# Reissue order of the input and residual loads in the middle of the hand-written schedule

A Trainium2 kernel in Tile, reviewed for correctness before it was run.

## The reference

~~~python
import numpy as np
import jax
import jax.numpy as jnp
def _softmax(x, axis=-1):
    return jax.nn.softmax(x, axis=axis)
def _gelu(x):
    return jax.nn.gelu(x, approximate=True)
def _silu(x):
    return jax.nn.silu(x)
def _sigmoid(x):
    return jax.nn.sigmoid(x)
def _layernorm(x, axis=-1, eps=1e-05):
    m = jnp.mean(x, axis=axis, keepdims=True)
    v = jnp.var(x, axis=axis, keepdims=True)
    return (x - m) / jnp.sqrt(v + eps)
def _scatter_add(tgt, idx, src, axis=0):
    return tgt.at[idx].add(src)
def _segment_sum(src, seg, n):
    return jax.ops.segment_sum(src, seg, n)
kernel_name = 'mk_cond_resid_d1_seqx_r2_4806c4'
def setup_inputs(seed: int=0):
    np.random.seed(seed)
    _w = jnp.asarray
    def _rec_inputs():
        import jax
        import jax.numpy as jnp
        _rk = jax.random.key(seed)
        x = 0.000341 + 1 * jax.random.normal(jax.random.fold_in(_rk, 1), (4, 1024, 512), jnp.float32)
        _lenS = 1024 - jax.random.randint(jax.random.fold_in(_rk, 7), (4,), 0, max(1, 1024 // 4) + 1, jnp.int32)
        _lenS2 = 1024 - jax.random.randint(jax.random.fold_in(_rk, 8), (4,), 0, max(1, 1024 // 4) + 1, jnp.int32)
        cond_512 = -0.003599 + 1.01223 * jax.random.normal(jax.random.fold_in(_rk, 11), (4, 256), jnp.float32)
        return (x, cond_512)
    x, cond_512 = _rec_inputs()
    def _L0_cond_setup():
        import jax, jax.numpy as jnp
        import numpy as np
        B, L, D = (8, 1024, 512)
        key = jax.random.key(seed)
        k0, k1, k2, k3 = jax.random.split(key, 4)
        hidden0 = jax.random.normal(k0, (B, D // 2), dtype=jnp.float32)
        hidden1 = jax.random.normal(k1, (B, D // 2), dtype=jnp.float32)
        x = jax.random.normal(k2, (B, L, D), dtype=jnp.float32)
        W = jax.random.normal(k3, (3 * D, D), dtype=jnp.float32) * (1.0 / np.sqrt(3 * D))
        b = jnp.zeros((D,), dtype=jnp.float32)
        return {'hidden0': hidden0, 'hidden1': hidden1, 'x': x, 'W': W, 'b': b}
    _L0_cond_all = _L0_cond_setup()
    _L0_cond_in = {k: v for k, v in _L0_cond_all.items() if k in ('W', 'b')}
    del _L0_cond_all
    return {'x': x, 'cond_512': cond_512, 'L0_cond_W': _L0_cond_in['W'], 'L0_cond_b': _L0_cond_in['b']}
def reference(x, cond_512, L0_cond_W, L0_cond_b):
    import jax
    import jax.numpy as jnp
    def _L0_cond_ref(hidden0, hidden1, x, W, b):
        import jax, jax.numpy as jnp
        import numpy as np
        B, L, D = (8, 1024, 512)
        hidden = jnp.concatenate([hidden0, hidden1], axis=-1)
        x_mean = jnp.mean(x, axis=1, keepdims=True)
        ones_L = jnp.ones((1, L, 1), dtype=x.dtype)
        fused = jnp.concatenate([x, x_mean * ones_L, hidden[:, None, :] * ones_L], axis=-1)
        relation = jax.nn.relu(jnp.einsum('bld,do->blo', fused, W) + b)
        return relation
    x = x + _L0_cond_ref(cond_512, cond_512, x, L0_cond_W, L0_cond_b)
    return x
_drawn_inputs = setup_inputs
def setup_inputs(seed=0):
    import zlib
    import numpy as np
    out = dict(_drawn_inputs(seed))
    spreads = {'L0_cond_b': (0.0, 0.1)}
    factors = {}
    for name, (base, spread) in spreads.items():
        noise = np.random.default_rng([zlib.crc32(name.encode()), seed]).standard_normal(out[name].shape)
        drawn = base * np.exp(spread * noise) if base else spread * noise
        out[name] = jnp.asarray(drawn.astype(out[name].dtype))
    for name, factor in factors.items():
        out[name] = (out[name] * factor).astype(out[name].dtype)
    return out
~~~

## The kernel before

This version passed the check below.

~~~python
from contextlib import ExitStack
import concourse.bass as bass
import concourse.tile as tile
from concourse import mybir
from concourse._compat import with_exitstack
from concourse.masks import make_identity
F32 = mybir.dt.float32
F32R = mybir.dt.float32r
BF16 = mybir.dt.bfloat16
AF = mybir.ActivationFunctionType
ALU = mybir.AluOpType
AX = mybir.AxisListType
PSUM = bass.MemoryType.PSUM
WAYS = "KKKKKKKKKKKKBBBBBBBBBBBBBBBBIIII"
ORDER = """
W0@a fill X0.0 X0.1 W1 fill relu fill W2 fill W3 fill Z2.0 Z2.2 y0.0@d y0.1@a y0.2@p fill T0.0 T0.1 h0.0 T0.2 T0.3
fill wh0r@d h0.1 wh0l@d p0.0.0 wl0r@p l0.0@d h0.2 wl0l@p y1.0@d y1.1@a p0.0.1 h0.3 l0.1@d T1.0 T1.1 T1.2 T1.3 wh1@d
h1.0 p0.0.2 l1.0@d h1.1 p0.1.0 p1.0.0 Z2.1 h1.2 p0.1.1 l0.2@d l0.3@d wl1@p p1.0.2 l1.1@d h1.3 p1.0.1 Z2.3 p1.1.0 wh2@a
l1.2@d p1.1.1 p0.2.0 wl2@p l1.3@d Z3.0 p1.2.0 p0.2.1 wh3@a Z3.2 p1.2.1 p0.1.2 p1.1.2 wl3@d Z3.1 p0.3.0 p1.3.0 p0.3.1
p1.3.1 Z3.3 p0.2.2 p1.2.2 T2.0 h2.0 T2.3 p0.3.2 p1.3.2 h2.3 l2.0@d T2.1 l2.3@p h2.1 T2.2 l2.1@d h2.2 l2.2@d Z4.0 Z4.2
Z4.1 Z4.3 C V B p2.0 p3.0 p2.3 p3.3 K0@a T3.0 h3.0 p2.1 p3.1 T3.3 h3.3 K1@a l3.0@d T3.1 l3.3@p h3.1 p2.2 p3.2 T3.2
l3.1@d h3.2 l3.2@d Z5.0 Z5.2 Z5.1 Z5.3 p4.0 p4.3 p5.0 K2@d t3 M1 p5.3 M0 t2 T4.0 h4.0 T4.3 p4.1 l4.0@d h4.3 T4.1 p5.1
l4.3@p h4.1 T4.2 M2 p4.2 M3 l4.1@d h4.2 p5.2 l4.2@d K3@d ac0@p Z6.0 t0 p6.0 t1 Z6.2 ac1@d g0.0 p6.3 p7.0 d0.0 Z6.1
g0.1 p7.3 d0.1 g1.0 p6.1 K4@a Z6.3 T5.1 T5.3 d1.0 T5.2 K5@a Z7.0 T5.0 as0 to0 g1.1 h5.1 p7.1 Z7.2 m0.0 g2.0 l5.1@p
m0.1 p6.2 Z7.1 h5.2 m0.2 p7.2 m0.3 h5.3 Z7.3 Z8.0 Z8.2 Z8.1 Z8.3 X0.2 X1.0 K6@a p8.1 l5.3@p l5.2@d h5.0 p10.1 f0 d1.1
p9.1 fa0 p10.3 l5.0@d vh0 d2.0 p8.2 g2.1 vl0 p11.2 K7@a T6.3 d2.1 p11.3 T6.2 h6.3 p8.0 T6.0 l6.3@p T6.1 Z9.0 pb0 p10.0
bc0@a h6.0 p10.2 b1@p h6.1 l6.0@d p9.3 h6.2 b2@d p9.0 as1 to1 p9.2 r1@a l6.1@p l6.2@d p12.3 r2@a m1.0 K9@a p8.3 F1@p
S1 Z9.2 X1.1 Z9.1 Z9.3 T7.3 p11.0 T7.1 h7.3 p12.2 b0@p m1.1 h7.1 p12.0 T7.2 K8@a p12.1 b3@p g3.0 T7.0 Z10.0 p11.1
K10@a m1.2 h7.2 d3.0 p13.1 m1.3 h7.0 p14.0 l7.0@d f1 b4@p p13.3 r0@a l7.2@d p14.1 r3@a T8.2 l7.3@p p15.0 fa1 p13.0
T8.0 vh1 F2@p S2 Z10.2 p15.1 K11@a vl1 p13.2 F0@d S0 Z10.1 b6@p p15.2 T8.3 pb1 l7.1@p p14.3 bc1@a as2 p14.2 K13 F3@p
r6@a p16.0 K12 h8.3 p15.3 K14 h8.2 l8.3@p T8.1 p17.0 b5@d h8.1 p19.3 b9@p h8.0 p17.3 r4@a l8.0@d p19.2 to2 g3.1 l8.2@d
F4@p S4 Z10.3 S3 X3.0 p16.2 r5@a m2.0 p18.3 K15 b8@p p18.2 m2.1 p16.3 d3.1 m2.2 p19.0 m2.3 p18.1 F5@p S5 X2.0 X2.1
T9.0 p16.1 f2 fa2 p20.3 b11@p T9.3 p17.2 vh2 h9.0 vl2 p17.1 F6@p S6 X5.0 X3.1 X4.0 h9.3 T9.2 p19.1 l8.1@d b7@p p20.0
pb2 p18.0 bc2@a l9.3@p h9.2 p20.2 K17 r7@a p20.1 K16 as3 F7@p S7 X4.1 X7.0 X6.1 X5.1 p22.2 T9.1 l9.0@d p21.3 h9.1
T10.0 r8@a p21.1 l9.1@p K19 r11@a p22.1 r9@a l9.2@d b10@p p22.0 r14@a K18 p21.2 r13@a T10.1 h10.0 p24.2 F13@p S13
T10.2 h10.1 p24.1 T10.3 h10.2 F8@p F9@d S9 S8 X6.0 p21.0 r15@a p24.0 r10@a F11@p S11 X7.1 K20 h10.3 p22.3 K21 r17@a
p23.1 to3 r21@a p23.0 F10@p S10 m3.0 r18@a p23.3 r20@a m3.1 p26.1 l10.3@p m3.2 p25.0 K22 F21@p S21 p23.2 m3.3 r22@a
p26.2 F15@p S15 f3 p24.3 r12@a fa3 p27.3 F17@p S17 K23 vh3 p25.1 r16@a vl3 p25.2 r19@a F16@p S16 r23@a p26.0 l10.0@d
p25.3 F19@p S19 pb3 p26.3 bc3@a F12@p S12 P28 p27.1 K25 p27.2 l10.2@d P30 F18@p p28.2 F14@d S14 S18 r25@a p30.2
l10.1@p K26 p28.0 F25@d S25 P31l p27.0 F23@p S23 r26@a p30.0 K24 p31.2l F26@p K27 p31.0l r24@a p31.1l P29 p31.3l F20@p
p30.3 P31r F31l S31l S26 F22@d S22 S20 p29.1 p28.1 r27@d p29.0 F24@d S24 F27@p p28.3 p29.3 F28 S28 S27 p30.1 p29.2 F30
S30 p31.1r F29 S29 p31.0r p31.3r p31.2r F31r S31r
""".split()
@with_exitstack
def kernel_body(
    ctx: ExitStack,
    tc: tile.TileContext,
    x: bass.AP,
    cond: bass.AP,
    W: bass.AP,
    b: bass.AP,
    out: bass.AP,
):
    nc = tc.nc
    B, L, D = x.shape
    H = cond.shape[1]
    P, Q, NQ = 128, 32, 4
    J = D // P
    KH = H // P
    NK = L // P
    NT = B * NK
    LAST = NT - 1
    HALF = D // 2
    S_BUFS, O_BANKS, Z_BUFS, X_SLOTS, PARKS = 14, 5, 3, 6, 12
    E = 4
    UNITS = [(0, 1), (1, 1), (2, 2), (4, 2), (6, 2)] + [(t, 4) for t in range(8, NT, 4)]
    BY_PE = (0, 1)
    Y_PARTS = {0: [(0, 1), (1, 1), (2, 2)], 1: [(0, 2), (2, 2)]}
    X_SLOT = [2, 3, 4, 5, 0, 1, 2, 3]
    X_PARTS = {0: [(0, 1), (1, 1), (2, 2)]}
    W_SLOT, COND_SLOT = 0, 1
    big = ctx.enter_context(tc.tile_pool(name="big", bufs=1))
    banks = ctx.enter_context(tc.tile_pool(name="banks", bufs=1, space=PSUM))
    ctx.enter_context(tc.manual_schedule())
    def sb(name, shape, dtype=F32):
        return big.tile(shape, dtype, name=name)
    xs = [sb(f"x{i}", [P, 4, D]) for i in range(X_SLOTS)]
    zs = [sb(f"z{i}", [P, 4 * NQ, P]) for i in range(Z_BUFS)]
    w_hi = sb("w_hi", [P, J, D], F32R)
    w_lo = sb("w_lo", [P, J, D], F32R)
    w_mean = sb("w_mean", [P, J, D])
    his = [sb(f"hi{i}", [P, D], F32R) for i in range(S_BUFS)]
    los = [sb(f"lo{i}", [P, D], F32R) for i in range(S_BUFS)]
    parks = [sb(f"o{i}", [P, D]) for i in range(PARKS)]
    biases = [sb(f"bias{r}", [P, D]) for r in range(B)]
    wc = sb("wc", [P, KH, D])
    turned = [sb(f"xT{i}", [P, D]) for i in range(2)]
    terms = [sb(f"term{i}", [P, D]) for i in range(2)]
    conds = [sb(f"cond{i}", [P, D]) for i in range(2)]
    fold = sb("fold", [P // 2, D])
    v_acc = sb("v_acc", [P, D], F32R)
    b_sb = sb("b_sb", [P, D])
    c_sb = biases[B - 1][:Q, :H]
    ones = sb("ones", [P, P], F32R)
    warm = sb("warm", [P, P], BF16)
    cT = sb("cT", [P, KH, Q])
    sums = sb("sums", [P, B, J, 5])
    tot = sb("tot", [P, B, J])
    pre = sb("pre", [P, J, 2])
    one = sb("one", [P, 1])
    ident = terms[1][:, :P]
    ps_o = [banks.tile([P, D], F32, name=f"po{i}") for i in range(O_BANKS)]
    ps_x = [banks.tile([P, D], F32, name=f"px{i}") for i in range(2)]
    acc = banks.tile([P, D], F32, name="acc")
    nc_of = {"d": nc.vector, "a": nc.scalar, "p": nc.gpsimd}
    xv = x.rearrange("r (k p) d -> r p k d", p=P)
    ov = out.rearrange("r (k p) d -> r p k d", p=P)
    zv = x.rearrange("r (n t) (i d) -> r i t n d", t=Q, i=NQ)
    Wv = W.rearrange("(s q j e) o -> s j q e o", s=3, j=J, e=E)
    nc.vector.memset(warm, 0.0)
    nc.vector.memset(one, 1.0)
    nc.vector.memset(c_sb, 0.0)
    nc.vector.memset(sums, 0.0)
    make_identity(nc, ident)
    nc.gpsimd.memset(b_sb, 0.0)
    nc.gpsimd.memset(ones.bitcast(F32), 1.0)
    def fill():
        nc.tensor.matmul(
            ps_o[2], lhsT=warm, rhs=warm.rearrange("p (o d) -> p o d", o=1).to_broadcast([P, 4, P]),
            start=True, stop=True,
        )
    tasks = {}
    def task(name):
        def put(f):
            assert name not in tasks, name
            tasks[name] = f
        return put
    def dma(e, **kw):
        (nc.scalar if e == "a" else nc.sync).dma_start(**kw)
    def x_tile(t):
        return xs[X_SLOT[t // 4]][:, t % 4, :]
    unit_of = [u for u, (_, n) in enumerate(UNITS) for _ in range(n)]
    row_units = [[u for u, (t, _) in enumerate(UNITS) if t // NK == r] for r in range(B)]
    place, used = {}, 0
    for u, (t0, n) in enumerate(UNITS):
        for j in range(J):
            place[u, j] = (used + j * n // 4) % S_BUFS, j * n % 4 * P
        used += n
    def z_of(u):
        t0, n = UNITS[u]
        return zs[(t0 // 4 - 1) % Z_BUFS][:, t0 % 4 * NQ : (t0 % 4 + n) * NQ]
    @task("relu")
    def _(e):
        nc.scalar.activation(one, one, AF.Relu)
    for u, (t0, n) in enumerate(UNITS):
        r, k0 = divmod(t0, NK)
        if u in BY_PE:
            continue
        z = z_of(u)
        for i in range(NQ):
            @task(f"Z{u}.{i}")
            def _(e, z=z, r=r, i=i, k0=k0, n=n):
                dma(e, out=z[i * Q : (i + 1) * Q], in_=zv[r, i, :, k0 * NQ : (k0 + n) * NQ, :])
    for j in range(J):
        @task(f"W{j}")
        def _(e, j=j):
            dma(e, out=xs[W_SLOT][:, j], in_=Wv[0, j])
        @task(f"M{j}")
        def _(e, j=j):
            dma(e, out=w_mean[:, j], in_=Wv[1, j])
    @task("V")
    def _(e):
        dma(
            e, out=xs[COND_SLOT].rearrange("p (s k) o -> p s k o", s=2),
            in_=W[2 * D : 3 * D].rearrange("(s p k) o -> p s k o", p=P, k=KH),
        )
    @task("C")
    def _(e):
        dma(e, out=c_sb[:B], in_=cond)
    @task("B")
    def _(e):
        dma(e, out=b_sb[0:1, :], in_=b.rearrange("(o d) -> o d", o=1))
    for g in range(NT // 4):
        for h, (i, n) in enumerate(X_PARTS.get(g, [(0, 2), (2, 2)])):
            @task(f"X{g}.{h}")
            def _(e, g=g, i=i, n=n):
                r, k = divmod(4 * g + i, NK)
                dma(e, out=xs[X_SLOT[g]][:, i : i + n], in_=xv[r, :, k : k + n, :])
    for j in range(J):
        for h, d in (("", slice(0, D)), ("l", slice(0, HALF)), ("r", slice(HALF, D))):
            @task(f"wh{j}{h}")
            def _(e, j=j, d=d):
                src, dst = xs[W_SLOT][:, j, d], w_hi[:, j, d]
                if e == "a":
                    nc.scalar.activation(dst, src, AF.Copy)
                else:
                    nc_of[e].tensor_copy(dst, src)
            @task(f"wl{j}{h}")
            def _(e, j=j, d=d):
                nc_of[e].tensor_tensor(w_lo[:, j, d], xs[W_SLOT][:, j, d], w_hi[:, j, d].bitcast(F32), ALU.subtract)
    def gathered(t):
        return parks[PARKS - 1 - t]
    for t in range(sum(UNITS[u][1] for u in BY_PE)):
        for h, (j0, n) in enumerate(Y_PARTS.get(t, [(0, J)])):
            @task(f"y{t}.{h}")
            def _(e, t=t, j0=j0, n=n):
                dst = gathered(t).rearrange("p (j a e) -> p j a e", j=J, e=E)[:, j0 : j0 + n]
                src = x_tile(t).rearrange("p (a j e) -> p j a e", j=J, e=E)[:, j0 : j0 + n]
                if e == "a":
                    nc.scalar.activation(dst, src, AF.Copy)
                else:
                    nc_of[e].tensor_copy(dst, src)
    for u, (t0, n) in enumerate(UNITS):
        r = t0 // NK
        s = row_units[r].index(u)
        for j in range(J):
            buf, col = place[u, j]
            m = n * P
            if u == 0:
                xT = ((ps_x[0], ps_x[1], ps_o[4], ps_o[4])[j])[:, j % 2 * m : (j % 2 + 1) * m]
            elif u in BY_PE:
                xT = (acc, ps_o[3], ps_x[0], ps_x[1])[j][:, :m]
            else:
                xT = (turned if j % 2 else ps_x)[j // 2][:, :m]
            @task(f"T{u}.{j}")
            def _(e, u=u, j=j, t0=t0, n=n, xT=xT):
                if u in BY_PE:
                    for i in range(n):
                        v = gathered(t0 + i)[:, j * P : (j + 1) * P]
                        nc.tensor.transpose(xT[:, i * P : (i + 1) * P], v, ident)
                    return
                nc.vector.transpose(
                    xT.rearrange("p (n q e) -> p n q e", q=Q // E, e=E),
                    z_of(u).rearrange("p n (q j e) -> p n j q e", j=J, e=E)[:, :, j],
                )
            @task(f"h{u}.{j}")
            def _(e, r=r, j=j, s=s, xT=xT, buf=buf, col=col, m=m):
                nc.scalar.activation(
                    his[buf][:, col : col + m], xT, AF.Copy, accum_out=sums[:, r, j, s : s + 1]
                )
            @task(f"l{u}.{j}")
            def _(e, xT=xT, buf=buf, col=col, m=m):
                nc_of[e].tensor_tensor(
                    los[buf][:, col : col + m], xT, his[buf][:, col : col + m].bitcast(F32), ALU.subtract
                )
    for q in range(NQ):
        @task(f"t{q}")
        def _(e, q=q):
            nc.vector.transpose(
                cT[q * Q : (q + 1) * Q],
                c_sb.rearrange("r (q a k) -> r q k a", q=NQ, k=KH)[:, q],
            )
    for k in range(KH):
        @task(f"ac{k}")
        def _(e, k=k):
            nc_of[e].tensor_tensor(wc[:, k], xs[COND_SLOT][:, k], xs[COND_SLOT][:, KH + k], ALU.add)
    for r in range(B):
        for k in range(KH):
            @task(f"g{r}.{k}")
            def _(e, r=r, k=k):
                nc.scalar.activation(terms[k], wc[:, k], AF.Copy, scale=cT[:, k, r : r + 1])
            @task(f"d{r}.{k}")
            def _(e, r=r, k=k):
                nc.gpsimd.tensor_tensor(conds[r % 2], conds[r % 2] if k else b_sb, terms[k], ALU.add)
        @task(f"to{r}")
        def _(e, r=r, n=len(row_units[r])):
            on = nc_of[e or "p"]
            add, v = on.tensor_tensor, sums[:, r]
            if n == 5:
                add(pre, v[:, :, :2], v[:, :, 2:4], ALU.add)
                add(pre[:, :, 0], pre[:, :, 0], v[:, :, 4], ALU.add)
                v = pre
            add(tot[:, r], v[:, :, 0], v[:, :, 1], ALU.add)
            on.tensor_scalar(tot[:, r], tot[:, r], 1.0 / L, None, ALU.mult)
        @task(f"as{r}")
        def _(e, r=r):
            nc.scalar.activation(acc, conds[r % 2], AF.Copy)
        for j in range(J):
            @task(f"m{r}.{j}")
            def _(e, r=r, j=j):
                nc.vector.scalar_tensor_tensor(
                    acc, w_mean[:, j, :], tot[:, r, j : j + 1], acc, ALU.mult, ALU.add
                )
        low, high = slice(0, P // 2), slice(P // 2, P)
        @task(f"f{r}")
        def _(e, low=low, high=high):
            nc.scalar.activation(fold, acc[high], AF.Copy)
        @task(f"fa{r}")
        def _(e, low=low):
            nc.vector.tensor_tensor(acc[low], acc[low], fold, ALU.add)
        @task(f"vh{r}")
        def _(e, low=low):
            nc.scalar.activation(v_acc[low], acc[low], AF.Copy)
        @task(f"vl{r}")
        def _(e, low=low, high=high):
            nc.vector.tensor_tensor(v_acc[high], acc[low], v_acc[low].bitcast(F32), ALU.subtract)
        @task(f"pb{r}")
        def _(e):
            nc.tensor.matmul(acc, lhsT=ones, rhs=v_acc, start=True, stop=True)
        @task(f"bc{r}")
        def _(e, r=r):
            nc.scalar.activation(biases[r], acc, AF.Copy)
    done = []
    def bank(t, h=0):
        return ps_o[(t + h) % O_BANKS]
    def product(t, j, n, h=None):
        u = unit_of[t]
        buf, col = place[u, j]
        a = (his, los, his)[n][buf]
        col += (t - UNITS[u][0]) * P
        m = (w_hi, w_hi, w_lo)[n][:, j]
        v = bank(t, h or 0)
        if h is not None:
            m, v = m[:, h * HALF : (h + 1) * HALF], v[:, :HALF]
        key = (t, h)
        nc.tensor.matmul(
            v, lhsT=a[:, col : col + P], rhs=m, start=WAYS[t] != "I" and key not in done,
            stop=done.count(key) == 3 * J - 1, skip_group_check=True,
        )
        done.append(key)
    for t in range(NT):
        for j in range(J):
            for n in range(3):
                @task(f"p{t}.{j}.{n}")
                def _(e, t=t, j=j, n=n):
                    product(t, j, n)
            @task(f"p{t}.{j}")
            def _(e, t=t, j=j):
                for n in range(3):
                    product(t, j, n)
            for h in range(2):
                @task(f"p{t}.{j}{'lr'[h]}")
                def _(e, t=t, j=j, h=h):
                    for n in range(3):
                        product(t, j, n, h)
    park_of = {t: i % PARKS for i, t in enumerate(t for t in range(NT) if WAYS[t] != "I")}
    for t in range(NT):
        r, k = divmod(t, NK)
        if t == LAST:
            for h in range(2):
                d = slice(h * HALF, (h + 1) * HALF)
                @task(f"P{t}{'lr'[h]}")
                def _(e, t=t, r=r, h=h, d=d):
                    nc.scalar.activation(bank(t, h)[:, :HALF], biases[r][:, d], AF.Copy)
                @task(f"F{t}{'lr'[h]}")
                def _(e, t=t, h=h, d=d):
                    nc.vector.scalar_tensor_tensor(
                        x_tile(t)[:, d], bank(t, h)[:, :HALF], 0.0, x_tile(t)[:, d], ALU.max, ALU.add
                    )
                @task(f"S{t}{'lr'[h]}")
                def _(e, t=t, r=r, k=k, d=d):
                    dma(e, out=ov[r, :, k, d], in_=x_tile(t)[:, d])
            continue
        @task(f"S{t}")
        def _(e, t=t, r=r, k=k):
            dma(e, out=ov[r, :, k, :], in_=x_tile(t))
        if WAYS[t] == "I":
            @task(f"P{t}")
            def _(e, t=t, r=r):
                nc.scalar.activation(bank(t), biases[r], AF.Copy)
            @task(f"F{t}")
            def _(e, t=t):
                nc.vector.scalar_tensor_tensor(x_tile(t), bank(t), 0.0, x_tile(t), ALU.max, ALU.add)
            continue
        o = parks[park_of[t]]
        if WAYS[t] == "K":
            @task(f"K{t}")
            def _(e, t=t, o=o):
                if e == "d":
                    nc.vector.tensor_copy(o, bank(t))
                else:
                    nc.scalar.activation(o, bank(t), AF.Copy)
            @task(f"b{t}")
            def _(e, o=o, r=r):
                nc_of[e].tensor_tensor(o, o, biases[r], ALU.add)
        else:
            @task(f"K{t}")
            def _(e, t=t, o=o, r=r):
                nc.vector.tensor_tensor(o, bank(t), biases[r], ALU.add)
        @task(f"r{t}")
        def _(e, o=o):
            if e == "d":
                nc.vector.tensor_scalar(o, o, 0.0, None, ALU.max)
            else:
                nc.scalar.activation(o, o, AF.Relu)
        @task(f"F{t}")
        def _(e, t=t, o=o):
            if e == "g":
                nc.vector.scalar_tensor_tensor(x_tile(t), o, 0.0, x_tile(t), ALU.max, ALU.add)
            else:
                nc_of[e].tensor_tensor(x_tile(t), o, x_tile(t), ALU.add)
    for name in ORDER:
        if name == "fill":
            fill()
            continue
        name, _, engine = name.partition("@")
        tasks.pop(name)(engine)
_INS = ["x", "cond_512", "L0_cond_W", "L0_cond_b"]
_OUTS = [((4, 1024, 512), "float32")]
def kernel(**inputs):
    import numpy as _np
    import concourse.bacc as _bacc
    import concourse.tile as _tile
    from concourse import mybir as _mybir
    from concourse.bass_utils import run_bass_kernel_spmd as _run
    nc = _bacc.Bacc("TRN2", target_bir_lowering=False, num_devices=1)
    arrays, args = {}, []
    for name in _INS:
        a = _np.ascontiguousarray(inputs[name])
        arrays[f"in_{name}_dram"] = a
        args.append(nc.dram_tensor(f"in_{name}_dram", a.shape, _mybir.dt.from_np(a.dtype), kind="ExternalInput").ap())
    for i, (shape, dtype) in enumerate(_OUTS):
        dt = _mybir.dt.from_np(_np.dtype(dtype))
        args.append(nc.dram_tensor(f"out_{i}_dram", shape, dt, kind="ExternalOutput").ap())
    with _tile.TileContext(nc) as tc:
        kernel_body(tc, *args)
    r = _run(nc, [arrays], core_ids=[0])
    return r.results[0]["out_0_dram"]
~~~

## The change

The change reworks the middle of `ORDER` so that the loads feeding the final residual add are spread among the `Z` loads and the stores instead of being bunched late. Row-1 groups such as `X2.0` and `X3.0` move up between the `Z9` parts, and `X2.1` and `X3.1` go beside the `Z10` parts. `X5.0` and the `X4` pair follow the first stores. The arithmetic, the buffers and the engine of each compute task stay as they were, so the result is meant to be unchanged while the load queue stays evenly filled.

~~~diff
--- before.py
+++ after.py
@@ -22,25 +22,25 @@
 l3.1@d h3.2 l3.2@d Z5.0 Z5.2 Z5.1 Z5.3 p4.0 p4.3 p5.0 K2@d t3 M1 p5.3 M0 t2 T4.0 h4.0 T4.3 p4.1 l4.0@d h4.3 T4.1 p5.1
 l4.3@p h4.1 T4.2 M2 p4.2 M3 l4.1@d h4.2 p5.2 l4.2@d K3@d ac0@p Z6.0 t0 p6.0 t1 Z6.2 ac1@d g0.0 p6.3 p7.0 d0.0 Z6.1
 g0.1 p7.3 d0.1 g1.0 p6.1 K4@a Z6.3 T5.1 T5.3 d1.0 T5.2 K5@a Z7.0 T5.0 as0 to0 g1.1 h5.1 p7.1 Z7.2 m0.0 g2.0 l5.1@p
 m0.1 p6.2 Z7.1 h5.2 m0.2 p7.2 m0.3 h5.3 Z7.3 Z8.0 Z8.2 Z8.1 Z8.3 X0.2 X1.0 K6@a p8.1 l5.3@p l5.2@d h5.0 p10.1 f0 d1.1
-p9.1 fa0 p10.3 l5.0@d vh0 d2.0 p8.2 g2.1 vl0 p11.2 K7@a T6.3 d2.1 p11.3 T6.2 h6.3 p8.0 T6.0 l6.3@p T6.1 Z9.0 pb0 p10.0
-bc0@a h6.0 p10.2 b1@p h6.1 l6.0@d p9.3 h6.2 b2@d p9.0 as1 to1 p9.2 r1@a l6.1@p l6.2@d p12.3 r2@a m1.0 K9@a p8.3 F1@p
-S1 Z9.2 X1.1 Z9.1 Z9.3 T7.3 p11.0 T7.1 h7.3 p12.2 b0@p m1.1 h7.1 p12.0 T7.2 K8@a p12.1 b3@p g3.0 T7.0 Z10.0 p11.1
-K10@a m1.2 h7.2 d3.0 p13.1 m1.3 h7.0 p14.0 l7.0@d f1 b4@p p13.3 r0@a l7.2@d p14.1 r3@a T8.2 l7.3@p p15.0 fa1 p13.0
-T8.0 vh1 F2@p S2 Z10.2 p15.1 K11@a vl1 p13.2 F0@d S0 Z10.1 b6@p p15.2 T8.3 pb1 l7.1@p p14.3 bc1@a as2 p14.2 K13 F3@p
+p9.1 fa0 p10.3 l5.0@d vh0 d2.0 p8.2 g2.1 vl0 p11.2 K7@a T6.3 d2.1 p11.3 T6.2 h6.3 p8.0 T6.0 l6.3@p T6.1 Z9.0 X2.0 Z9.2
+pb0 p10.0 bc0@a h6.0 p10.2 b1@p h6.1 l6.0@d p9.3 h6.2 b2@d p9.0 as1 to1 p9.2 r1@a l6.1@p l6.2@d p12.3 r2@a m1.0 K9@a
+p8.3 F1@p S1 Z9.1 X3.0 Z9.3 T7.3 p11.0 T7.1 h7.3 p12.2 b0@p m1.1 h7.1 p12.0 T7.2 K8@a p12.1 b3@p g3.0 T7.0 p11.1 K10@a
+m1.2 h7.2 d3.0 p13.1 m1.3 h7.0 p14.0 l7.0@d f1 b4@p p13.3 r0@a l7.2@d p14.1 r3@a T8.2 l7.3@p p15.0 fa1 p13.0 T8.0 vh1
+F2@p S2 Z10.0 X2.1 Z10.2 p15.1 K11@a vl1 p13.2 F0@d S0 Z10.1 b6@p p15.2 T8.3 pb1 l7.1@p p14.3 bc1@a as2 p14.2 K13 F3@p
 r6@a p16.0 K12 h8.3 p15.3 K14 h8.2 l8.3@p T8.1 p17.0 b5@d h8.1 p19.3 b9@p h8.0 p17.3 r4@a l8.0@d p19.2 to2 g3.1 l8.2@d
-F4@p S4 Z10.3 S3 X3.0 p16.2 r5@a m2.0 p18.3 K15 b8@p p18.2 m2.1 p16.3 d3.1 m2.2 p19.0 m2.3 p18.1 F5@p S5 X2.0 X2.1
-T9.0 p16.1 f2 fa2 p20.3 b11@p T9.3 p17.2 vh2 h9.0 vl2 p17.1 F6@p S6 X5.0 X3.1 X4.0 h9.3 T9.2 p19.1 l8.1@d b7@p p20.0
-pb2 p18.0 bc2@a l9.3@p h9.2 p20.2 K17 r7@a p20.1 K16 as3 F7@p S7 X4.1 X7.0 X6.1 X5.1 p22.2 T9.1 l9.0@d p21.3 h9.1
-T10.0 r8@a p21.1 l9.1@p K19 r11@a p22.1 r9@a l9.2@d b10@p p22.0 r14@a K18 p21.2 r13@a T10.1 h10.0 p24.2 F13@p S13
-T10.2 h10.1 p24.1 T10.3 h10.2 F8@p F9@d S9 S8 X6.0 p21.0 r15@a p24.0 r10@a F11@p S11 X7.1 K20 h10.3 p22.3 K21 r17@a
-p23.1 to3 r21@a p23.0 F10@p S10 m3.0 r18@a p23.3 r20@a m3.1 p26.1 l10.3@p m3.2 p25.0 K22 F21@p S21 p23.2 m3.3 r22@a
-p26.2 F15@p S15 f3 p24.3 r12@a fa3 p27.3 F17@p S17 K23 vh3 p25.1 r16@a vl3 p25.2 r19@a F16@p S16 r23@a p26.0 l10.0@d
-p25.3 F19@p S19 pb3 p26.3 bc3@a F12@p S12 P28 p27.1 K25 p27.2 l10.2@d P30 F18@p p28.2 F14@d S14 S18 r25@a p30.2
-l10.1@p K26 p28.0 F25@d S25 P31l p27.0 F23@p S23 r26@a p30.0 K24 p31.2l F26@p K27 p31.0l r24@a p31.1l P29 p31.3l F20@p
-p30.3 P31r F31l S31l S26 F22@d S22 S20 p29.1 p28.1 r27@d p29.0 F24@d S24 F27@p p28.3 p29.3 F28 S28 S27 p30.1 p29.2 F30
-S30 p31.1r F29 S29 p31.0r p31.3r p31.2r F31r S31r
+F4@p S4 Z10.3 X3.1 S3 p16.2 r5@a m2.0 p18.3 K15 b8@p p18.2 m2.1 p16.3 d3.1 m2.2 p19.0 m2.3 p18.1 F5@p S5 X5.0 T9.0
+p16.1 f2 fa2 p20.3 b11@p T9.3 p17.2 vh2 h9.0 vl2 p17.1 F6@p S6 X4.0 X4.1 h9.3 T9.2 p19.1 l8.1@d b7@p p20.0 pb2 p18.0
+bc2@a l9.3@p h9.2 p20.2 K17 r7@a p20.1 K16 as3 F7@p S7 X7.0 X6.1 X5.1 p22.2 T9.1 l9.0@d p21.3 h9.1 T10.0 r8@a p21.1
+l9.1@p K19 r11@a p22.1 r9@a l9.2@d b10@p p22.0 r14@a K18 p21.2 r13@a T10.1 h10.0 p24.2 F13@p S13 T10.2 h10.1 p24.1
+T10.3 h10.2 F8@p F9@d S9 S8 X6.0 p21.0 r15@a p24.0 r10@a F11@p S11 X7.1 K20 h10.3 p22.3 K21 r17@a p23.1 to3 r21@a
+p23.0 F10@p S10 m3.0 r18@a p23.3 r20@a m3.1 p26.1 l10.3@p m3.2 p25.0 K22 F21@p S21 p23.2 m3.3 r22@a p26.2 F15@p S15 f3
+p24.3 r12@a fa3 p27.3 F17@p S17 K23 vh3 p25.1 r16@a vl3 p25.2 r19@a F16@p S16 r23@a p26.0 l10.0@d p25.3 F19@p S19 pb3
+p26.3 bc3@a F12@p S12 P28 p27.1 K25 p27.2 l10.2@d P30 F18@p p28.2 F14@d S14 S18 r25@a p30.2 l10.1@p K26 p28.0 F25@d
+S25 P31l p27.0 F23@p S23 r26@a p30.0 K24 p31.2l F26@p K27 p31.0l r24@a p31.1l P29 p31.3l F20@p p30.3 P31r F31l S31l
+S26 F22@d S22 S20 p29.1 p28.1 r27@d p29.0 F24@d S24 F27@p p28.3 p29.3 F28 S28 S27 p30.1 p29.2 F30 S30 p31.1r F29 S29
+p31.0r p31.3r p31.2r F31r S31r
 """.split()
 @with_exitstack
 def kernel_body(
     ctx: ExitStack,
~~~

## The check

The check is the build for the chip, then a run in the instruction-level simulator with its race detector on. The run must end, and the outputs must be finite and agree with the reference within bounds. The ways it can end:

A. it passes
B. a data race: two accesses to the same memory (SBUF, PSUM or DRAM) that nothing orders, a PSUM bank conflict among them
C. a semaphore race: a wait that different increments can meet, or an increment or clear that is not ordered with a wait and can change what the wait sees
D. deadlock or hang: instructions wait on each other for ever, whether the build finds the cycle, the simulator stops, or the run times out
E. NaN or inf turns up in an output or on the way
F. wrong values: finite, but they differ from the reference by more than the check allows
G. a read of memory that was never written or still holds another tile's data, or an access out of bounds
H. the build refuses the kernel: no space, an operand or instruction that the hardware rules do not allow, or a check of the builder such as low-precision accumulation
I. the chip stops the program with an error

## The review, before the run

Only `ORDER` changes. Each name runs once through `tasks.pop(name)(engine)`. A missing or repeated name can therefore matter as much as a wrong position. A repeated name would raise a KeyError, but nothing checks that `tasks` is empty at the end. It cannot be empty in any case, because `p{t}.{j}`, `p{t}.{j}.{n}` and the `l`/`r` variants are alternatives.

**Transposing loads.** `Z9.*` writes `zs[(24//4-1)%3] = zs[2]`, last read by `T6.*`. All four `T6` tasks precede `Z9.0`. `Z10.*` writes `zs[0]`, last read by `T7.*`, and all four precede the new place of `Z10.0`. All eight parts are present. Safe.

**Reused x slots.** `X_SLOT = [2, 3, 4, 5, 0, 1, 2, 3]`.
- `X4.0` and `X4.1` overwrite slot 0, the W staging. The last reader, `wl3@d`, is far earlier.
- `X5.0` and `X5.1` overwrite slot 1, the condition weights. `ac0` and `ac1` are earlier.
- `X6.0` overwrites tiles 0 and 1 after `S0` and `S1`. `X6.1` overwrites tiles 2 and 3 after `S2` and `S3`.
- `X7.0` overwrites tiles 4 and 5 after `S4` and `S5`. `X7.1` follows `S6` and `S7`.
- Slots 4 and 5 (`X2`, `X3`) are first uses, so moving them early is free.

Tile derives the semaphores from these accesses in program order, so no write-after-read hazard is left open.

**Completeness of the residual loads.** The loop defines three parts for group 0 and two for each of groups 1 to 7, which makes 17.
- The old list had `X0.0 X0.1 X0.2 X1.0 X1.1 X2.0 X2.1 X3.0 X3.1 X4.0 X4.1 X5.0 X5.1 X6.0 X6.1 X7.0 X7.1`, all 17.
- The new list has `X0.0 X0.1`, `X0.2 X1.0`, `X2.0`, `X3.0`, `X2.1`, `X3.1`, `X5.0`, `X4.0 X4.1`, `X7.0 X6.1 X5.1`, `X6.0`, `X7.1`, which is 16.
- `X1.1` is gone. Its old place, `S1 Z9.2 X1.1 Z9.1 Z9.3`, is now `S1 Z9.1 X3.0 Z9.3`.

**What `X1.1` supplied.** With `g=1, i=2, n=2` it fills `xs[3][:, 2:4]` with row 0, k = 6 and 7, that is `x_tile(6)` and `x_tile(7)`. `X_PARTS` overrides only group 0, so `X1.0` still loads just `xs[3][:, 0:2]`.

No other task writes those bytes early. W stages in slot 0, the condition weights in slot 1, and the `Z` loads go to `zs`. The only other load into `xs[3][:, 2:4]` is `X7.1`, which comes after `S7`.

**Who reads it.** `WAYS[6]` and `WAYS[7]` are `K`, so `F6@p` and `F7@p` run `nc_of[e].tensor_tensor(x_tile(t), o, x_tile(t), ALU.add)`. GpSimd reads 512 floats on each of 128 partitions that nothing has written. `S6` and `S7` then send the sums to output rows 768 to 1023 of batch 0. The simulator holds NaN there, so the sum would be NaN if the read is let through. The other operand, `parks[6]` or `parks[7]`, is sound: `K6@a`, `b6@p` and `r6@a` all precede `F6`, and tile 7 is the same.

**Other residual tiles.** Tiles 0–5 and 8–31 each have their load before their `F` task.

**PSUM, numerics, deadlock.** The order of `p`, `K`, `P`, `h`, `l` and the bias tasks is unchanged relative to one another. Banks, start flags and the hi/lo split are therefore as in the passing version. Moving loads adds no backward dependency, since every wait points to an earlier name in the list. The build has no shape or space change to refuse.

The place that deserves least trust is the first residual add of tile 6. The remaining doubt is whether the fault is reported as an unwritten read or as the NaN it yields.

A 2%, B 1%, C 0%, D 1%, E 32%, F 1%, G 62%, H 1%, I 0%.

Forecast: G

## The result

The version read memory that it had not written, or went out of bounds.

~~~text
RuntimeError: Attempt to read data for sbuf tensor x3_66 (id: 9) accessed memory that's uninitialized
~~~

## The repair

A later version passed the same check. Against the failing version:

~~~diff
--- before.py
+++ after.py
@@ -22,24 +22,24 @@
 l3.1@d h3.2 l3.2@d Z5.0 Z5.2 Z5.1 Z5.3 p4.0 p4.3 p5.0 K2@d t3 M1 p5.3 M0 t2 T4.0 h4.0 T4.3 p4.1 l4.0@d h4.3 T4.1 p5.1
 l4.3@p h4.1 T4.2 M2 p4.2 M3 l4.1@d h4.2 p5.2 l4.2@d K3@d ac0@p Z6.0 t0 p6.0 t1 Z6.2 ac1@d g0.0 p6.3 p7.0 d0.0 Z6.1
 g0.1 p7.3 d0.1 g1.0 p6.1 K4@a Z6.3 T5.1 T5.3 d1.0 T5.2 K5@a Z7.0 T5.0 as0 to0 g1.1 h5.1 p7.1 Z7.2 m0.0 g2.0 l5.1@p
-m0.1 p6.2 Z7.1 h5.2 m0.2 p7.2 m0.3 h5.3 Z7.3 Z8.0 Z8.2 Z8.1 Z8.3 X0.2 X1.0 K6@a p8.1 l5.3@p l5.2@d h5.0 p10.1 f0 d1.1
-p9.1 fa0 p10.3 l5.0@d vh0 d2.0 p8.2 g2.1 vl0 p11.2 K7@a T6.3 d2.1 p11.3 T6.2 h6.3 p8.0 T6.0 l6.3@p T6.1 Z9.0 X2.0 Z9.2
-pb0 p10.0 bc0@a h6.0 p10.2 b1@p h6.1 l6.0@d p9.3 h6.2 b2@d p9.0 as1 to1 p9.2 r1@a l6.1@p l6.2@d p12.3 r2@a m1.0 K9@a
-p8.3 F1@p S1 Z9.1 X3.0 Z9.3 T7.3 p11.0 T7.1 h7.3 p12.2 b0@p m1.1 h7.1 p12.0 T7.2 K8@a p12.1 b3@p g3.0 T7.0 p11.1 K10@a
-m1.2 h7.2 d3.0 p13.1 m1.3 h7.0 p14.0 l7.0@d f1 b4@p p13.3 r0@a l7.2@d p14.1 r3@a T8.2 l7.3@p p15.0 fa1 p13.0 T8.0 vh1
-F2@p S2 Z10.0 X2.1 Z10.2 p15.1 K11@a vl1 p13.2 F0@d S0 Z10.1 b6@p p15.2 T8.3 pb1 l7.1@p p14.3 bc1@a as2 p14.2 K13 F3@p
-r6@a p16.0 K12 h8.3 p15.3 K14 h8.2 l8.3@p T8.1 p17.0 b5@d h8.1 p19.3 b9@p h8.0 p17.3 r4@a l8.0@d p19.2 to2 g3.1 l8.2@d
-F4@p S4 Z10.3 X3.1 S3 p16.2 r5@a m2.0 p18.3 K15 b8@p p18.2 m2.1 p16.3 d3.1 m2.2 p19.0 m2.3 p18.1 F5@p S5 X5.0 T9.0
-p16.1 f2 fa2 p20.3 b11@p T9.3 p17.2 vh2 h9.0 vl2 p17.1 F6@p S6 X4.0 X4.1 h9.3 T9.2 p19.1 l8.1@d b7@p p20.0 pb2 p18.0
-bc2@a l9.3@p h9.2 p20.2 K17 r7@a p20.1 K16 as3 F7@p S7 X7.0 X6.1 X5.1 p22.2 T9.1 l9.0@d p21.3 h9.1 T10.0 r8@a p21.1
-l9.1@p K19 r11@a p22.1 r9@a l9.2@d b10@p p22.0 r14@a K18 p21.2 r13@a T10.1 h10.0 p24.2 F13@p S13 T10.2 h10.1 p24.1
-T10.3 h10.2 F8@p F9@d S9 S8 X6.0 p21.0 r15@a p24.0 r10@a F11@p S11 X7.1 K20 h10.3 p22.3 K21 r17@a p23.1 to3 r21@a
-p23.0 F10@p S10 m3.0 r18@a p23.3 r20@a m3.1 p26.1 l10.3@p m3.2 p25.0 K22 F21@p S21 p23.2 m3.3 r22@a p26.2 F15@p S15 f3
-p24.3 r12@a fa3 p27.3 F17@p S17 K23 vh3 p25.1 r16@a vl3 p25.2 r19@a F16@p S16 r23@a p26.0 l10.0@d p25.3 F19@p S19 pb3
-p26.3 bc3@a F12@p S12 P28 p27.1 K25 p27.2 l10.2@d P30 F18@p p28.2 F14@d S14 S18 r25@a p30.2 l10.1@p K26 p28.0 F25@d
-S25 P31l p27.0 F23@p S23 r26@a p30.0 K24 p31.2l F26@p K27 p31.0l r24@a p31.1l P29 p31.3l F20@p p30.3 P31r F31l S31l
-S26 F22@d S22 S20 p29.1 p28.1 r27@d p29.0 F24@d S24 F27@p p28.3 p29.3 F28 S28 S27 p30.1 p29.2 F30 S30 p31.1r F29 S29
-p31.0r p31.3r p31.2r F31r S31r
+m0.1 p6.2 Z7.1 h5.2 m0.2 p7.2 m0.3 h5.3 Z7.3 Z8.0 Z8.2 Z8.1 Z8.3 X0.2 X1.0 X1.1 K6@a p8.1 l5.3@p l5.2@d h5.0 p10.1 f0
+d1.1 p9.1 fa0 p10.3 l5.0@d vh0 d2.0 p8.2 g2.1 vl0 p11.2 K7@a T6.3 d2.1 p11.3 T6.2 h6.3 p8.0 T6.0 l6.3@p T6.1 Z9.0 X2.0
+Z9.2 pb0 p10.0 bc0@a h6.0 p10.2 b1@p h6.1 l6.0@d p9.3 h6.2 b2@d p9.0 as1 to1 p9.2 r1@a l6.1@p l6.2@d p12.3 r2@a m1.0
+K9@a p8.3 F1@p S1 Z9.1 X3.0 Z9.3 T7.3 p11.0 T7.1 h7.3 p12.2 b0@p m1.1 h7.1 p12.0 T7.2 K8@a p12.1 b3@p g3.0 T7.0 p11.1
+K10@a m1.2 h7.2 d3.0 p13.1 m1.3 h7.0 p14.0 l7.0@d f1 b4@p p13.3 r0@a l7.2@d p14.1 r3@a T8.2 l7.3@p p15.0 fa1 p13.0
+T8.0 vh1 F2@p S2 Z10.0 X2.1 Z10.2 p15.1 K11@a vl1 p13.2 F0@d S0 Z10.1 b6@p p15.2 T8.3 pb1 l7.1@p p14.3 bc1@a as2 p14.2
+K13 F3@p r6@a p16.0 K12 h8.3 p15.3 K14 h8.2 l8.3@p T8.1 p17.0 b5@d h8.1 p19.3 b9@p h8.0 p17.3 r4@a l8.0@d p19.2 to2
+g3.1 l8.2@d F4@p S4 Z10.3 X3.1 S3 p16.2 r5@a m2.0 p18.3 K15 b8@p p18.2 m2.1 p16.3 d3.1 m2.2 p19.0 m2.3 p18.1 F5@p S5
+X5.0 T9.0 p16.1 f2 fa2 p20.3 b11@p T9.3 p17.2 vh2 h9.0 vl2 p17.1 F6@p S6 X4.0 X4.1 h9.3 T9.2 p19.1 l8.1@d b7@p p20.0
+pb2 p18.0 bc2@a l9.3@p h9.2 p20.2 K17 r7@a p20.1 K16 as3 F7@p S7 X7.0 X6.1 X5.1 p22.2 T9.1 l9.0@d p21.3 h9.1 T10.0
+r8@a p21.1 l9.1@p K19 r11@a p22.1 r9@a l9.2@d b10@p p22.0 r14@a K18 p21.2 r13@a T10.1 h10.0 p24.2 F13@p S13 T10.2
+h10.1 p24.1 T10.3 h10.2 F8@p F9@d S9 S8 X6.0 p21.0 r15@a p24.0 r10@a F11@p S11 X7.1 K20 h10.3 p22.3 K21 r17@a p23.1
+to3 r21@a p23.0 F10@p S10 m3.0 r18@a p23.3 r20@a m3.1 p26.1 l10.3@p m3.2 p25.0 K22 F21@p S21 p23.2 m3.3 r22@a p26.2
+F15@p S15 f3 p24.3 r12@a fa3 p27.3 F17@p S17 K23 vh3 p25.1 r16@a vl3 p25.2 r19@a F16@p S16 r23@a p26.0 l10.0@d p25.3
+F19@p S19 pb3 p26.3 bc3@a F12@p S12 P28 p27.1 K25 p27.2 l10.2@d P30 F18@p p28.2 F14@d S14 S18 r25@a p30.2 l10.1@p K26
+p28.0 F25@d S25 P31l p27.0 F23@p S23 r26@a p30.0 K24 p31.2l F26@p K27 p31.0l r24@a p31.1l P29 p31.3l F20@p p30.3 P31r
+F31l S31l S26 F22@d S22 S20 p29.1 p28.1 r27@d p29.0 F24@d S24 F27@p p28.3 p29.3 F28 S28 S27 p30.1 p29.2 F30 S30 p31.1r
+F29 S29 p31.0r p31.3r p31.2r F31r S31r
 """.split()
 @with_exitstack
 def kernel_body(
~~~

## Why

**The fault.** The reordered `ORDER` no longer contains the name `X1.1`. The version that passed had it in `S1 Z9.2 X1.1 Z9.1 Z9.3`. The failing version has `S1 Z9.1 X3.0 Z9.3` at that point, and `X1.1` appears nowhere else. The old list held all 17 `X` parts and the new one holds 16.

**What that load supplied.** For g = 1 the default parts `[(0, 2), (2, 2)]` apply, since `X_PARTS` has an entry only for group 0. `X1.0` therefore fills `xs[3][:, 0:2]`, and `X1.1` would have filled `xs[3][:, 2:4]`. By `x_tile`, with `X_SLOT[1]` equal to 3, those bytes are tiles 6 and 7. The only other load into them is `X7.1`, which stands after `S7` in the list.

**Why nothing caught it earlier.** A task exists for every part, but it emits an instruction only when its name is reached in `tasks.pop(name)(engine)`. No line asks whether a needed name is left over. A bare test that `tasks` is empty would not serve, because the whole, split and half forms of the products are alternatives. With no DMA issued there is no write for the later read to depend on.

**How the message comes about.** The first task in code order to touch those bytes is `F6@p`. `WAYS[6]` is `K`, so it runs `nc_of[e].tensor_tensor(x_tile(t), o, x_tile(t), ALU.add)` on GpSimd. It reads `xs[3][:, 2]`, 512 floats on each of 128 partitions, before writing them in place. The tile was made by `sb(f"x{i}", [P, 4, D])`, so its name is `x3`. That matches `sbuf tensor x3_66` in the message. The read was refused, so the run stopped before any output could be compared.

`F7@p` would meet the same gap in `xs[3][:, 3]`. The store `S6` is not the first reader, since it follows `F6`, which writes the tile.

**The repair.** The only change of content is one name: `X0.2 X1.0 K6@a` becomes `X0.2 X1.0 X1.1 K6@a`. The many other lines of that diff are the same names in the same order, wrapped differently. The repair cures the fault. The missing bytes are really loaded, the load stands before `F6@p`, and Tile can order the add behind it.

The new place needs no further wait. It is the first write to that half of slot 3, and `X7.1` still comes after `S6` and `S7`.

The exact position is not forced by correctness. The earlier version passed with `X1.1` further down, though in the old order. Another place before `F6@p` in the new order is not run.

**What is not at fault.** The moves of `X2.0`, `X2.1`, `X3.0`, `X3.1`, `X4.1`, `X5.0` and the `Z9` and `Z10` parts all survive unchanged in the version that passed.

**What is not settled.** The message names the tensor but no offset, engine or instruction. That tile 6 and not tile 7 tripped it follows from the order of `F6@p` and `F7@p` on the same engine, not from the tool text.

## On a chip

Yes, by the code: no DMA would fill `xs[3][:, 2:4]` before the adds, since `X7.1` comes after `S7`, so `F6@p` and `F7@p` would add whatever bytes that SBUF held, and `S6` and `S7` would store the sums to rows 768 to 1023 of batch 0. That gives wrong output without any wait or hang to betray it. This rests on the code alone and is not run on a chip.

## The review in hindsight

The review was right in cause and in letter. The deciding step was listing the `X` parts on both sides and counting them, 17 against 16, under "Completeness of the residual loads". It then carried the missing part to its bytes, "it fills `xs[3][:, 2:4]`", and to its first readers, `F6@p` and `F7@p`. The tool's `x3` is that tile.

It also looked for any other early writer of those bytes and found none; the one other load, `X7.1`, comes after `S7`. That closed the possibility that stale but written data would be read, which would have pointed to wrong values instead.

Its split between G and E was a real doubt, since unwritten memory is filled with NaN. The run settles it: the read itself was refused. The parts it called safe, among them the moved `Z` loads and the reuse of the x slots, stand unchanged in the version that passed.

## What to carry to other kernels

When a hand-written schedule is reordered, compare the set of names before and after, as well as their positions. A name that is popped from a table raises an error if it is repeated or unknown, but says nothing if it is left out. For each missing name, work out the bytes it wrote, then find the next reader and any other writer of them. Where some tasks are alternatives, count each family of loads and stores on its own against the loop that defines it.
